# A change to a kernel

A Trainium2 kernel in raw Bass. Each change is traced through the code before it is run; then its result is given, and at the end why.

## The inputs

The reference program's inputs, by name, type and shape:

~~~text
L0_attn_hidden_states: float32 [1, 4096, 256]
L0_attn_position_embeddings: float32 [25, 256]
L0_attn_Wq: float32 [256, 256]
L0_attn_Wk: float32 [256, 256]
L0_attn_Wv: float32 [256, 256]
L0_attn_Wpost: float32 [256, 256]
L0_attn_Wrel: float32 [256, 256]
L0_attn_per_dim_scale: float32 [32]
L0_ffn_norm_weight: float32 [256]
L0_ffn_router_weight: float32 [8, 256]
L0_ffn_gate_up_weight: float32 [8, 1408, 256]
L0_ffn_down_weight: float32 [8, 256, 704]
L0_ffn_residual_alpha: float32 []
~~~

## The kernel

This version passes the check below. Parts that the changes do not touch are left out, as marked.

~~~python
from contextlib import ExitStack
import numpy as np
import concourse.bass as bass
from concourse import mybir
ALU = mybir.AluOpType
ACT = mybir.ActivationFunctionType
F32 = mybir.dt.float32
F32R = mybir.dt.float32r
I32 = mybir.dt.int32
AX_X = mybir.AxisListType.X
P = 128
T, D = 4096, 256
KD = D // P
H, DH = 8, 32
HM = 5
HC = P // DH
CHUNK, PAST = 12, 12
CTX = CHUNK + PAST
NPOS = CTX + 1
# ... lines 20 to 23 left out
GB = 9
GQ = GB * CHUNK
GK = GQ + PAST
NWIN = 3
NG = -(-(-(-T // CHUNK)) // GB)
# ... lines 29 to 33 left out
E, HID = 8, 704
TT = T // P
NB = (2 * T + E * (P - 1)) // P
NB_MIN = 2 * T // P
HALF = HID // 2
HCH = -(-HID // P)
HIDP = HCH * P
GU_COLS = KD * 2 * HID
WC = GU_COLS + HCH * D
NRING = 3
HI, LO = 0, 1
PASSES = ((HI, HI), (HI, LO), (LO, HI))
REST = HID - (HCH - 1) * P
NPC = 4
# ... lines 48 to 53 stand in the diff
TB = 8
# ... lines 55 to 72 stand in the diff
    c[:, C_ONE:C_ONE + P] = 1.0
    c[:, C_IOTA:C_IOTA + P] = p[None, :]
    blk = np.repeat(ORDER, CHUNK)
    before = blk[PAST:][None, :] - blk[:, None]
    c[:GK, C_MASK:C_MASK + GQ] = (before >= 0) & (before <= 1)
    c[:, C_TOK:C_TOK + TT] = P * np.arange(TT)[None, :] + p[:, None] + 1
    c[:, C_OOB] = OOB + 1 + p
    c[:, C_BLK:C_BLK + NB] = P * np.arange(NB)[None, :]
    c[:, C_EXP:C_EXP + E] = np.arange(E)[None, :]
    row = (blk + 1) * CHUNK + np.tile(np.arange(CHUNK), GB + 1)
    c[row, C_IN + np.arange(GK)] = 1.0
    c[np.arange(GK), C_OUT + np.roll(row, -PAST)] = 1.0
    key = np.arange(GK)
# ... lines 86 to 92 stand in the diff
            n = 4 * int(np.prod(shape[1:]))
            if at is None:
                at = cursor[0]
                cursor[0] += -(-n // 32) * 32
            return nc.alloc_sbuf_tensor_at(name, shape, dt, offset=at)
        def sem(name):
            return ctx.enter_context(nc.semaphore(name))
        psum = ctx.enter_context(nc.psum_tensor("psum", [P, 8, 512], F32))
        const = sb("const", [P, NC])
        att_w = sb("att_w", [P, 2, KD, D])
        WQ, WK = range(2)
        vp_w = sb("vp_w", [P, 2, 2, KD, D], F32R)
        WV, WP = range(2)
        rel_bd = sb("rel_bd", [P, KD, HC, NPOS])
        q_scale = sb("q_scale", [P, 8])
        gat_i = sb("gat_i", [P, NB], I32)
        sca_i = sb("sca_i", [P, NB], I32)
        slot_w = sb("slot_w", [P, NB])
        blk_slot = sb("blk_slot", [1, NB], I32)
# ... lines 112 to 133 stand in the diff
        sizes = dict(win=(NWIN + 1) * D, xnT=2 * KD * GK, qT=4 * KD * GQ, kT=4 * KD * GK, bd=2 * H * NPOS,
# ... lines 135 to 145 stand in the diff
        kT = at["kT"].rearrange("p (b k n) -> p b k n", b=4, k=KD)
        v1 = at["v1"].rearrange("p (b h n) -> p b h n", b=5, h=H)
        bd = at["bd"].rearrange("p (b n h) -> p b n h", b=2, h=H)
        spread = at["rep"].rearrange("p (b h n) -> p b h n", b=2, h=H)
        relT = at["relT"].rearrange("p (b k n) -> p b k n", b=2, k=KD)
        shifted = at["shb"].rearrange("p (b a n h) -> p b a n h", b=2, h=H, a=2)
        ex = at["ex"].rearrange("p (b h n) -> p b h n", b=2, h=H)
        o_sb = at["o"].rearrange("p (h n) -> p h n", h=H)
        res = at["res"].rearrange("p (b d) -> p b d", b=2)
        xv = sb("xv", [P, 2, KD, GK], F32R)
        oT_hi = sb("oT_hi", [P, KD, GK], F32R)
        oT_lo = sb("oT_lo", [P, KD, GK], F32R)
        xT = sb("xT", [P, 2, 2, KD, P], F32R, at=arena_at)
        hT = sb("hT", [P, 2, 2, HCH, P], F32R, at=arena_at + 4 * 4 * KD * P)
# ... lines 160 to 165 stand in the diff
        small = sb("small", [P, 8, TT])
        e8 = sb("e8", [P, 8, E])
        e8i = sb("e8i", [P, 3, E], I32)
        sl_i = sb("sl_i", [P, 4, TT], I32)
        al = sb("al", [P, 2])
        be = spare[0:1, 0:3, :].rearrange("p a n -> p (a n)")[:, 0:NB * E].rearrange("p (n e) -> p n e", e=E)
        bef = sb("bef", [1, 4, NB])
        rden = sb("rden", [P, H])
        tab = spare[:, 13, 0:3 * NB].rearrange("p (a n) -> p a n", n=NB)
# ... lines 175 to 187 stand in the diff
        s_vpw = sem("s_vpw")
        s_vph = sem("s_vph")
# ... lines 190 to 193 left out
        s_raw = [sem(f"s_raw{i}") for i in range(NST)]
        s_hi = sem("s_hi")
        s_spl = sem("s_spl")
        s_wst = [sem(f"s_wst{i}") for i in range(PCS)]
        s_w = sem("s_w")
        s_st = sem("s_st")
        s_rt = sem("s_rt")
# ... lines 201 to 210 stand in the diff
        s_ea = sem("s_ea")
        s_cnt = sem("s_cnt")
# ... lines 213 to 218 left out
        s_win = [sem(f"s_win{i}") for i in range(NWIN + 1)]
# ... lines 220 to 224 left out
        s_stok = sem("s_stok")
        s_t = sem("s_t")
        s_te = sem("s_te")
        s_q = sem("s_q")
# ... lines 229 to 239 left out
        s_ex = sem("s_ex")
# ... lines 241 to 253 left out
        s_g = [sem(f"s_g{i}") for i in range(NXG)]
        s_xt = sem("s_xt")
# ... lines 256 to 259 left out
        s_sg = sem("s_sg")
        s_h = sem("s_h")
# ... lines 262 to 268 left out
        TPS = 4
        S_R = TT // TPS + 1
        S_HOT = S_R + 5
        S_OH = S_R + 11
        NBAT = 2 * TT // TB
# ... lines 274 to 280 stand in the diff
            return min((g + 1) * GQ, T) - g * GQ
        def stores(g, b):
            return sum(i % 2 == b for i in range(g + 1))
# ... lines 284 to 296 stand in the diff
                eng.wait_ge(s_xn, t + 1)
            else:
                eng.wait_ge(s_xnd, t - XND + 1)
        def logit_tiles(s):
            return range(TPS * (s - 1), TPS * s) if 1 <= s and TPS * s <= TT else range(0)
# ... lines 302 to 314 stand in the diff
            while t0 < end:
                n = min(end, (t0 // P + 1) * P) - t0
                rows.append((t0 // P, t0 % P, t0 - (g * GQ - PAST), n))
                t0 += n
            return rows
        def windows(g):
            return sum(len(near_rows(i)) if i < NWIN else 1 for i in range(g + 1) if window(i) == window(g))
# ... lines 322 to 329 left out
        def _(sp):
            def load_part(i):
                first, last = PARTS[i]
                sp.dma_start(x_all[:, first:last, :], tile_rows(x, i)).then_inc(s_x[i], 16)
# ... lines 334 to 340 stand in the diff
            for i, w in enumerate((wv, wpost)):
                sp.dma_start(vp_raw[:, i, :, :], w.rearrange("(k p) e -> p k e", p=P)).then_inc(s_vpw, 16)
            load_part(2)
            sp.dma_start(pos_s[:, :, :], pos_t.rearrange("(k p) e -> p k e", p=P)).then_inc(s_rb, 16)
            sp.dma_start(wrel_s, wrel.rearrange("(k p) e -> p k e", p=P)).then_inc(s_rb, 16)
            sp.dma_start(rt_w[:, 0, :, :], router_t.rearrange("(k p) e -> p k e", p=P)).then_inc(s_small, 16)
            for k in range(KD):
                sp.dma_start(nwp[:, k:k + 1], norm_w[:, k * P:(k + 1) * P].rearrange("a p -> p a")).then_inc(s_small, 16)
            sp.dma_start(al[:, 0:1], alpha.to_broadcast([P, 1])).then_inc(s_small, 16)
            sp.wait_ge(s_ini, 6)
            for g in range(NWIN):
                for tile, first, row, n in near_rows(g):
                    sp.wait_ge(s_xn, tile + 1)
                    sp.dma_start(win[row:row + n, window(g), :], xn_all[first:first + n, tile, :]).then_inc(
# ... lines 355 to 357 left out
            def rows_stored(done, g):
                for i, (first, last) in enumerate(PARTS):
                    if max(g * GQ - PAST, 0) < last * P and (g + 1) * GQ > first * P:
                        sp.wait_ge(done[i], 16)
            def load_window(g):
                b = window(g)
                if b < NWIN:
                    sp.wait_ge(s_t, g - NWIN + 1)
# ... lines 366 to 372 stand in the diff
                sp.dma_start(xw[PAST:PAST + tokens(g), g % NXW, :], x[g * GQ:g * GQ + tokens(g), :]).then_inc(
                    s_xr[g % NXW], 16)
            def flat_out(g):
                sp.wait_ge(s_bde, g + 1)
                sp.dma_start(bd_d[g], bd[0:GQ, g % 2, :, :].rearrange("q n h -> q (n h)")).then_inc(s_bdw[g % 2], 16)
            def shift_in(g):
                b = g % 2
                sp.wait_ge(s_bdw[b], 16 * (g // 2 + 1))
                if g >= 2:
                    sp.wait_ge(s_rep, g - 1)
                src = bd_d[g].rearrange("(n c) f -> n (c f)", c=CHUNK)[:, 0:CHUNK * CTX * H].rearrange(
# ... lines 384 to 386 left out
                sp.dma_start(dst[0:r, 0:half], src[0:NODD, :, half:2 * half]).then_inc(s_band[b], 16)
                sp.dma_start(dst[0:r, half:2 * half], src[0:NODD, :, 0:half]).then_inc(s_band[b], 16)
                sp.dma_start(dst[r:GQ, :], src[NODD:GB]).then_inc(s_band[b], 16)
            def load_expert(e, i):
                sp.wait_ge(s_w, 1 + 16 * ((e - NRING) * LPE + i))
                half, cols = i // NPC, slice(i % NPC * PC, (i % NPC + 1) * PC)
                sp.dma_start(w_ring[:, e % NRING, half, cols].bitcast(F32), w_split[e, :, half, cols]).then_inc(s_w, 16)
            load_x(0)
            load_x(1)
            for s in range(NG + NSTEP):
# ... lines 397 to 402 left out
                if 5 <= s:
                    g = s - 5
                    sp.wait_ge(s_r2, g + 1)
                    sp.dma_start(out[g * GQ:g * GQ + tokens(g), :], res[PAST:PAST + tokens(g), g % 2, :]).then_inc(
# ... lines 407 to 409 left out
            sp.wait_ge(s_tab, 7)
            for i in range(PCS):
                sp.wait_ge(s_wst[i], 16 * split_stores(NSPL + i))
            for e in range(NRING, E):
                done = sp.value_load(first_blk[0:1, e - 2:e - 1], min_val=1, max_val=NB)
                sp.wait_ge(s_dn, done)
                for i in range(LPE):
                    load_expert(e, i)
            sp.wait_ge(s_w, 1 + 16 * (E - NRING) * LPE)
            for i in range(2):
# ... lines 420 to 428 stand in the diff
                pool.tensor_tensor(xw[0:GK, g % NXW, :], xw[0:GK, g % NXW, :], win[0:GK, window(g), :],
                                   ALU.add).then_inc(s_xs, 1)
            def split(n):
                e, cols = piece(n)
                hi, lo = w_ring[:, split_slot(e), HI, cols], w_ring[:, split_slot(e), LO, cols]
                pool.wait_ge(s_hi, n + 1)
                pool.tensor_tensor(lo, raw[:, n % NST, :], hi.bitcast(F32), ALU.subtract).then_inc(s_spl, 1)
                if e >= NRING:
                    pool.wait_ge(s_spl, n + 1)
                    pool.dma_start(w_split[e, :, :, cols], w_ring[:, split_slot(e), :, cols].bitcast(F32)).then_inc(
# ... lines 439 to 447 stand in the diff
            pool.memset(win[:, NWIN, :], 0.0).then_inc(s_ini, 1)
            pool.memset(v1[:, :, :, DH:HV], 1.0).then_inc(s_ini, 1)
            pool.memset(o_sb[:, :, :], 0.0).then_inc(s_ini, 1)
            pool.memset(spread[:, :, :, :], 0.0).then_inc(s_ini, 1)
            pool.memset(xw[:, :, :], 0.0).then_inc(s_ini, 1)
            pool.wait_ge(s_vph, 1)
            pool.tensor_tensor(vp_w[:, LO, :, :, :], vp_raw[:, :, :, :], vp_w[:, HI, :, :, :].bitcast(F32),
                               ALU.subtract).then_inc(s_vpl, 1)
# ... lines 456 to 462 stand in the diff
                if s < NG:
                    add_x(s)
                if 0 <= s - 3 < NG:
                    g = s - 3
                    pool.wait_ge(s_ex, g + 1)
# ... lines 468 to 477 stand in the diff
                pool.wait_ge(s_y, b + 1)
                pool.wait_ge(s_sc, 16 * b)
                pool.indirect_dma_start(
                    out=out, out_offset=bass.IndirectOffsetOnAxis(ap=sca_i[:, b:b + 1], axis=0),
                    in_=y[:, b % 2, :], in_offset=None, bounds_check=T - 1, oob_is_err=False,
# ... lines 483 to 494 left out
        def _(act):
            act.wait_ge(s_qs, 1)
            act.activation(q_scale[:, 3:4], q_scale[:, 2:3], ACT.Exp, scale=-1.0).then_inc(s_ea, 1)
            act.wait_ge(s_qs, 2)
            act.activation(q_scale[:, 5:6], q_scale[:, 4:5], ACT.Ln).then_inc(s_ea, 1)
            def deviation(i):
                first, last = CHUNKS[i]
                act.wait_ge(s_st, i + 1)
                act.activation(small[:, 0, first:last], small[:, 1, first:last], ACT.Sqrt).then_inc(s_sq, 1)
            def normalise(first, last):
                for t in range(first, last):
                    act.activation(xn_all[:, t, :], x_all[:, t, :], ACT.Identity, bias=small[:, 6, t:t + 1],
                                   scale=small[:, 2, t:t + 1]).then_inc(s_xn, 1)
            def store_xn(i):
                first, last = PARTS[i]
# ... lines 510 to 524 stand in the diff
            def normed_evac(t):
                act.wait_ge(s_nt, t + 1)
                if t >= 2:
                    act.wait_ge(s_lg, t - 1)
                act.activation(nrmT[:, t % 2, :, :], psum[:, 4, D:2 * D].rearrange("p (k n) -> p k n", k=KD),
# ... lines 530 to 542 stand in the diff
                act.activation(w_ring[:, split_slot(e), HI, cols], raw[:, n % NST, :], ACT.Copy).then_inc(s_hi, 1)
            for i in range(2):
                deviation(i)
                act.wait_ge(s_nb, i + 1)
# ... lines 547 to 550 left out
            def round_x(b):
                act.wait_ge(s_xt, b + 1)
# ... lines 553 to 556 left out
                for k in range(KD):
                    ins = act.activation(xT[:, b % 2, HI, k, :], psum[:, x_bank(b), k * P:(k + 1) * P], ACT.Copy,
                                         scale=nwp[:, k:k + 1])
                ins.then_inc(s_xte, 1)
            def evac_x(g):
# ... lines 562 to 566 left out
                act.activation(xnT[:, g % 2, :, :], turned, ACT.Copy).then_inc(s_te, 1)
            def repeat(g):
# ... lines 569 to 573 left out
                act.activation(spread[0:GQ, g % 2, :, 0:CTX],
                               shifted[0:GQ, g % 2, :, :, :].rearrange("p a n h -> p h (a n)"), ACT.Copy).then_inc(s_rep, 1)
            act.wait_ge(s_qs, 3)
# ... lines 577 to 584 stand in the diff
                    deviation(2)
                if s == 3:
# ... lines 587 to 589 left out
                if s == S_R + 1:
                    act.wait_ge(s_ra, 1)
                    act.activation(tile8(2), tile8(1), ACT.Exp).then_inc(s_ea, 1)
                if 0 <= s - 3 < NG:
                    g = s - 3
                    act.wait_ge(s_s, g + 1)
                    sc = psum[0:GK, 0:HC, 0:KD * GQ]
                    act.activation(sc, sc, ACT.Tanh, scale=1.0 / SOFTCAP).then_inc(s_th, 1)
                    act.wait_ge(s_th, g + 1)
                    if g >= 2:
# ... lines 600 to 605 stand in the diff
                    repeat(s - 2)
                if s < NG:
# ... lines 608 to 610 left out
                    if s >= 5:
# ... lines 612 to 623 stand in the diff
                        act.wait_ge(s_s, s - 3)
# ... lines 625 to 630 stand in the diff
                        load_raw(n)
# ... lines 632 to 639 stand in the diff
            def silu(b):
                act.wait_ge(s_gt, b + 1)
# ... lines 642 to 648 stand in the diff
                    act.wait_ge(s_dn, b - 1)
# ... lines 650 to 657 left out
        def _(dve):
# ... lines 659 to 663 left out
            def row(i, shape):
# ... lines 665 to 670 stand in the diff
            dve.wait_ge(s_ea, 1)
# ... lines 672 to 683 left out
            dve.tensor_scalar(q_scale[:, 0:1], q_scale[:, 6:7], float(Q_SCALE), None, ALU.mult).then_inc(s_qs, 1)
# ... lines 685 to 695 left out
            def spread_of(i):
# ... lines 697 to 700 left out
                dve.scalar_tensor_tensor(out=small[:, 6, c], in0=mean[:, c], scalar=-1.0, in1=small[:, 2, c],
                                         op0=ALU.mult, op1=ALU.mult).then_inc(s_nb, 1)
            def token_scale():
# ... lines 704 to 707 left out
                dve.reciprocal(s_tok[:, :], small[:, 3, :]).then_inc(s_stok, 1)
# ... lines 709 to 711 left out
            def layernorm(t):
                dve.tensor_scalar(xn_all[:, t, :], x_all[:, t, :], mean[:, t:t + 1], small[:, 2, t:t + 1],
                                  ALU.subtract, ALU.mult).then_inc(s_xnd, 1)
            dve.wait_ge(s_small, 16 * 4)
            dve.tensor_tensor(rt_w[:, 1, :, :], rt_w[:, 0, :, :],
                              nwp[:, :].rearrange("p (k a) -> p k a", a=1).to_broadcast([P, KD, E]),
                              ALU.mult).then_inc(s_rtw, 1)
# ... lines 719 to 723 left out
            def routing():
                dve.wait_ge(s_lg, TT)
                dve.wait_ge(s_stok, 1)
# ... lines 727 to 779 left out
                dve.tensor_scalar(in_use[:, 0:1], e8i[0:1, 1, E - 1:E], 7, None, ALU.logical_shift_right).then_inc(s_tab, 1)
                dve.tensor_scalar(in_use[:, 1:2], e8i[0:1, 1, E - 1:E], 3, None, ALU.logical_shift_right).then_inc(s_tab, 1)
# ... lines 782 to 807 left out
                dve.tensor_scalar(blk_load[:, :], bef[:, 3, :], 16.0 * LPE, 1.0, ALU.mult, ALU.add).then_inc(s_tab, 1)
# ... lines 809 to 816 left out
                for j in range(NBAT):
# ... lines 818 to 825 left out
                    dve.tensor_tensor(ohb[j % 2][:, :, 0, :], ohb[j % 2][:, :, 0, :],
                                      per(const[:, C_TOK + t:C_TOK + t + TB], NB), ALU.mult).then_inc(s_oh, 1)
                yield
                dve.wait_ge(s_inv, 2 * TT)
# ... lines 830 to 833 left out
                link(dve.tensor_scalar(tab[:, 2, :], tab[:, 0, :], 0.0, const[:, C_OOB:C_OOB + 1], ALU.is_equal,
                                       ALU.mult))
# ... lines 836 to 838 left out
            def hidden(b):
                dve.wait_ge(s_up, b + 1)
# ... lines 841 to 850 stand in the diff
                    ins = dve.scalar_tensor_tensor(out=xT[:, b % 2, LO, k, :], in0=psum[:, x_bank(b), k * P:(k + 1) * P],
                                                   scalar=nwp[:, k:k + 1], in1=xT[:, b % 2, HI, k, :].bitcast(F32),
                                                   op0=ALU.mult, op1=ALU.subtract)
                ins.then_inc(s_xtl, 1)
            route = routing()
            def rest_v(g):
                dve.wait_ge(s_te, g + 1)
# ... lines 858 to 860 left out
            for s in range(NG + NSTEP):
# ... lines 862 to 867 left out
                if 0 <= s - 4 < NG:
# ... lines 869 to 871 left out
                    dve.reciprocal(rden[0:GQ, :], pv[:, :, DH:HV].rearrange("p h n -> p (h n)")).then_inc(s_rc, 1)
# ... lines 873 to 875 left out
                    dve.tensor_tensor(o_sb[0:GQ, :, :], pv[:, :, 0:DH],
                                      rden[0:GQ, :].rearrange("p (h n) -> p h n", n=1).to_broadcast([GQ, H, DH]),
                                      ALU.mult).then_inc(s_o, 1)
                if 0 <= s - 3 < NG:
                    g = s - 3
                    dve.wait_ge(s_ex, g + 1)
                    dve.tensor_tensor(ex[0:GK, g % 2, HM:H, :], ex[0:GK, g % 2, HM:H, :],
                                      mask.rearrange("p (a n) -> p a n", a=1).to_broadcast([GK, H - HM, GQ]),
                                      ALU.mult).then_inc(s_mkd, 1)
# ... lines 885 to 901 left out
                if 0 <= s - 2 < NG:
# ... lines 903 to 906 left out
                    dve.tensor_copy(relT[:, g % 2, :, :],
                                    psum[:, 3, 0:KD * GQ].rearrange("p (k n) -> p k n", k=KD)).then_inc(s_rte, 1)
                if s + 1 < NG:
                    rest_v(s + 1)
                if s < NG:
# ... lines 912 to 914 left out
                    dve.tensor_scalar(kT[:, s % 4, :, :], psum[:, 1, 0:KD * GK].rearrange("p (k n) -> p k n", k=KD),
                                      float(K_SCALE), None, ALU.mult).then_inc(s_ke, 1)
# ... lines 917 to 919 left out
                    dve.tensor_copy(bd[0:GQ, s % 2, :, :],
                                    psum[0:GQ, 5, D:D + H * NPOS].rearrange("p (h n) -> p n h", h=H)).then_inc(s_bde, 1)
# ... lines 922 to 932 left out
            def rest_h(b):
# ... lines 934 to 938 left out
                dve.tensor_copy(hT[REST:P, b % 2, HI, HCH - 1, :],
                                hT[REST:P, b % 2, LO, HCH - 1, :].bitcast(F32)).then_inc(s_htb, 1)
            def weigh(b):
# ... lines 942 to 944 left out
                dve.tensor_scalar(y[:, b % 2, :], psum[:, 6, 0:D], slot_w[:, b:b + 1], None, ALU.mult).then_inc(s_y, 1)
# ... lines 946 to 951 left out
        @block.tensor
# ... lines 953 to 958 stand in the diff
                    pe.wait_ge(s_nte, u + 1)
                    if u == 0:
                        pe.wait_ge(s_rtw, 1)
                    for k in range(KD):
                        ins = mm(psum[:, 4, u * E:(u + 1) * E], nrmT[:, u % 2, k, :], rt_w[:, 1, k, :], k == 0, k == KD - 1)
                    ins.then_inc(s_lg, 1)
# ... lines 965 to 971 stand in the diff
                hot = spare[:, 12, :]
                mm(psum[:, 4, 0:TT * E], tri, hot, True, True).then_inc(s_cnt, 1)
                mm(psum[:, 4, TT * E:2 * TT * E], ones, hot, True, True).then_inc(s_cnt, 1)
# ... lines 975 to 980 left out
            def turn(g):
                pe.wait_ge(s_win[window(g)], 16 * windows(g))
                if g:
                    pe.wait_ge(s_te, g)
                    pe.wait_ge(s_xvl, g)
# ... lines 986 to 992 stand in the diff
                pe.wait_ge(s_g[b % NXG], 16 * (b // NXG + 1))
# ... lines 994 to 997 left out
                    pe.wait_ge(s_ve, NG)
# ... lines 999 to 1005 stand in the diff
                slots[b] = pe.value_load(blk_slot[0:1, b:b + 1], min_val=0, max_val=NRING - 1)
                pe.wait_ge(s_xtl, b + 1)
                for j in (0, 1, 2, 3) if b else (2, 3, 0, 1):
                    if b and j == 0:
                        pe.wait_ge(s_sg, b)
                    if b and j == 2:
                        pe.wait_ge(s_h, b)
                    if not b and j == 2:
                        pe.wait_ge(s_ex, NG)
                    for k in range(KD):
                        for px, pw in PASSES:
                            first = (k * 2 * HID) + j * HALF
# ... lines 1018 to 1025 left out
            def turn_h(b):
                pe.wait_ge(s_h, b + 1)
                if b:
# ... lines 1029 to 1036 stand in the diff
                pe.wait_ge(s_htb, b + 1)
                if b:
                    pe.wait_ge(s_y, b)
                slot = slots[b] if b < NB_MIN else pe.value_load(blk_slot[0:1, b:b + 1], min_val=0, max_val=NRING - 1)
                for c in range(HCH):
                    for ph, pw in PASSES if c < HCH - 1 else PASSES[:2]:
                        first = GU_COLS + c * D
# ... lines 1044 to 1047 left out
            def values(g):
                pe.wait_ge(s_mkd, g + 1)
                pe.wait_ge(s_ve, g + 1)
                if g:
                    pe.wait_ge(s_ote, g)
                for h in (*range(HM, H), *range(HM)):
                    if h == 0:
                        pe.wait_ge(s_mk, g + 1)
                    head = HC * (h % KD) + h // KD
                    ins = mm(psum[0:GQ, 6, head * HV:(head + 1) * HV], ex[0:GK, g % 2, h, :], v1[0:GK, g % 5, head, :],
                             True, True)
                ins.then_inc(s_pv, 1)
# ... lines 1060 to 1068 left out
            def scores(g):
                if g:
                    pe.wait_ge(s_ex, g)
                pe.wait_ge(s_qe, min(g + 3, NG))
                pe.wait_ge(s_rte, g + 1)
                pe.wait_ge(s_te, min(g + 4, NG))
# ... lines 1075 to 1080 left out
                for k in range(KD):
                    for i in range(HC):
                        r = slice(DH * i, DH * (i + 1))
                        ins = mm(psum[0:GK, i, k * GQ:(k + 1) * GQ], kT[r, g % 4, k, :], qT[r, g % 4, k, :], False, k == KD - 1)
                ins.then_inc(s_s, 1)
            def turn_biases(g):
                pe.wait_ge(s_rep, g + 1)
# ... lines 1088 to 1121 stand in the diff
                    pe.wait_ge(s_bde, s)
                    pe.wait_ge(s_ve, s)
                pe.wait_ge(s_xvl, s + 1)
                for k in range(KD):
                    for px, pw in PASSES:
                        ins = mm(psum[0:GK, 5, 0:D], xv[:, px, k, :], vp_w[:, pw, WV, k, :],
                                 k == 0 and (px, pw) == PASSES[0], k == KD - 1 and (px, pw) == PASSES[-1])
                ins.then_inc(s_v, 1)
            def biases(s):
                pe.wait_ge(s_qe, s + 1)
                pe.wait_ge(s_ve, s + 1)
                for k in range(KD):
# ... lines 1134 to 1140 stand in the diff
                for k in range(KD):
                    ins = mm(psum[:, 3, m * NPOS:(m + 1) * NPOS], wrel_s[:, k, m * P:(m + 1) * P], pos_s[:, k, :],
# ... lines 1143 to 1147 left out
            for s in range(NG + NSTEP):
                if s == NG + 3:
                    pe.wait_ge(s_spl, NSPL - 1)
                    gate_up(0)
# ... lines 1152 to 1157 stand in the diff
                if lt:
                    logits(lt[0])
                if s == S_R:
                    logits(TT)
                if 0 <= s - 4 < NG:
# ... lines 1163 to 1170 stand in the diff
                    turn_out(s - 4)
                if 0 <= s - 2 < NG:
                    turn_biases(s - 2)
# ... lines 1174 to 1182 stand in the diff
                    pe.wait_ge(s_qs, 3 + KD * HC)
                if s < NG:
# ... lines 1185 to 1191 stand in the diff
            pe.wait_ge(s_spl, NSPL)
            blocks = pe.value_load(in_use[0:1, 0:1], min_val=NB_MIN, max_val=NB)
# ... lines 1194 to 1204 left out
def kernel(**inputs):
# ... lines 1206 to 1211 left out
    arrays = {
# ... lines 1213 to 1219 left out
        "dim_scale": np.ascontiguousarray(arr("L0_attn_per_dim_scale").reshape(DH, 1)),
        "norm_w": np.ascontiguousarray(arr("L0_ffn_norm_weight").reshape(1, D)),
        "router_t": turned(arr("L0_ffn_router_weight"), 1, 0),
        "w_raw": weights(arr("L0_ffn_gate_up_weight"), arr("L0_ffn_down_weight")),
        "alpha": np.ascontiguousarray(arr("L0_ffn_residual_alpha").reshape(1, 1)),
        "const": constants(),
# ... lines 1226 to 1233 stand in the diff
    program(nc, *args)
    r = _run(nc, [{"in_" + n: a for n, a in arrays.items()}], core_ids=[0])
    return r.results[0]["out"].reshape(1, T, D)
~~~

## The check

Each version is built for the chip and then run in the instruction-level simulator with its race detector on. The run must end, and the outputs must be finite and agree with the reference within bounds. A version can fail by a data race, a semaphore race, a deadlock, NaN or inf, wrong values, a read of memory that it has not written, or a refusal by the build. The simulator fills memory that was never written with NaN and refuses most reads of bytes that still belong to an earlier tile. The race detector takes semaphore waits and drains, with what follows from them, as order. Queue order serves between TensorE's matmuls and transposes, except in the row-tile case below; on another engine it does not order a compute instruction's write after an earlier compute instruction's read, whatever the distance. It also counts as data races, when nothing orders them, two engines on one PSUM bank and 32-partition quadrant, reads included; two matmuls from different row tiles of one tiling mode into one bank and quadrant; and two Pool instructions in which different Q7 cores both read or both write the same 16 partitions, the cores being counted from each operand's start partition. A wait on an engine's compute instruction covers its earlier compute instructions. Most reads of SBUF or PSUM bytes last written under another tensor's name are refused, padding included.

## Change 1, to the kernel above

~~~diff
--- before.py
+++ after.py
@@ -48,6 +48,7 @@
 PC = WC // NPC
 NST = 4
 NXG = 5
+DX = D + 4
 NXW = 7
 LPE = 2 * NPC
 PCS = 2 * NPC
@@ -55,18 +56,19 @@
 NSTEP = 5
 OOB = 2 * T
 ALPHA_LO, ALPHA_HI = -0.5, 2.0
-C_ID, C_TRI, C_ONE, C_IOTA = 0, P, 2 * P, 3 * P
-C_MASK = 4 * P
+C_TRI, C_ONE, C_IOTA = 0, P, 2 * P
+C_MASK = 3 * P
 C_TOK = C_MASK + GQ
 C_OOB = C_TOK + TT
 C_BLK = C_OOB + 1
 C_EXP = C_BLK + NB
-C_IN = C_EXP + E
+C_REP = C_EXP + E
+NC = C_REP + GK
+C_ID = NC
+C_IN = C_ID + P
 C_OUT = C_IN + GK
-C_REP = C_OUT + GK
-NC = C_REP + GK
 def constants():
-    c = np.zeros((P, NC), np.float32)
+    c = np.zeros((P, C_OUT + GK), np.float32)
     p = np.arange(P)
     c[:, C_ID:C_ID + P] = np.eye(P)
     c[:, C_TRI:C_TRI + P] = p[:, None] < p[None, :]
@@ -86,7 +88,7 @@
     c[:, C_REP:C_REP + GK] = (p % DH)[:, None] == (key // HK * CHUNK + key % CHUNK)[None, :]
     return c
 def program(nc, x, pos_t, wq, wk, wv, wpost, wrel, dim_scale, norm_w, router_t, w_raw, alpha, const_d,
-            xn_d, nrm_d, bd_d, w_split, out):
+            xn_d, bd_d, w_split, out):
     with ExitStack() as ctx:
         cursor = [-(-nc.sbuf_base // 32) * 32]
         def sb(name, shape, dt=F32, at=None):
@@ -112,22 +114,28 @@
         blk_load = sb("blk_load", [1, NB], I32)
         first_blk = sb("first_blk", [1, E], I32)
         in_use = sb("in_use", [1, 2], I32)
-        xg = sb("xg", [P, NXG, D])
-        ident = const[:, C_ID:C_ID + P]
+        xg_at = cursor[0]
+        xg = sb("xg", [P, NXG, DX])
         tri = const[:, C_TRI:C_TRI + P]
         ones = const[:, C_ONE:C_ONE + P]
         iota = const[:, C_IOTA:C_IOTA + P]
         mask = const[0:GK, C_MASK:C_MASK + GQ]
         keys_of = const[:, C_REP:C_REP + GK]
-        perm_in = const[0:GK, C_IN:C_IN + GK]
-        perm_out = const[0:GK, C_OUT:C_OUT + GK]
+        turns = sb("turns", [P, P + 2 * GK], F32R)
+        xg_m = sb("xg_m", [P, NXG, DX], F32R, at=xg_at)
+        ident_m = turns[:, 0:P]
+        perm_in = turns[0:GK, P:P + GK]
+        perm_out = turns[0:GK, P + GK:P + 2 * GK]
         ring_at = cursor[0]
         w_ring = sb("w_ring", [P, NRING, 2, WC], F32R)
         raw_at = cursor[0]
         raw = sb("raw", [P, NST, PC])
+        turns_raw = sb("turns_raw", [P, P + 2 * GK], at=raw_at + 4 * 2 * KD * D * 4)
         vp_raw = sb("vp_raw", [P, 2, KD, D], at=raw_at)
         xn_all = sb("xn_all", [P, TT, D], at=ring_at)
+        xn_m = sb("xn_m", [P, TT, D], F32R, at=ring_at)
         x_all = sb("x_all", [P, TT, D], at=ring_at + 2 * 2 * WC * 4)
+        spare_at = cursor[0]
         spare = sb("spare", [P, 15, D])
         def tile8(i):
             return spare[:, i, :].rearrange("p (t e) -> p t e", e=E)
@@ -135,11 +143,16 @@
                      shb=2 * H * CTX, rep=2 * H * DH, relT=2 * KD * GQ, v1=5 * H * HV, ex=2 * H * GQ, xw=NXW * D, o=D, res=2 * D)
         arena_at = cursor[0]
         arena = sb("arena", [P, sum(sizes.values())])
-        at, off = {}, 0
+        arena_m = sb("arena_m", [P, sum(sizes.values())], F32R, at=arena_at)
+        at, at_m, off = {}, {}, 0
         for name, n in sizes.items():
             at[name] = arena[:, off:off + n]
+            at_m[name] = arena_m[:, off:off + n]
             off += n
         win = at["win"].rearrange("p (b d) -> p b d", b=NWIN + 1)
+        win_m = at_m["win"].rearrange("p (b d) -> p b d", b=NWIN + 1)
+        o_m = at_m["o"].rearrange("p (h n) -> p h n", h=H)
+        spread_m = at_m["rep"].rearrange("p (b h n) -> p b h n", b=2, h=H)
         xw = at["xw"].rearrange("p (b d) -> p b d", b=NXW)
         xnT = at["xnT"].rearrange("p (b k n) -> p b k n", b=2, k=KD)
         qT = at["qT"].rearrange("p (b k n) -> p b k n", b=4, k=KD)
@@ -160,6 +173,7 @@
         assert 4 * KD * P + 4 * HCH * P <= sum(list(sizes.values())[:list(sizes).index("rep")])
         sg = spare[:, 0:6, :].rearrange("p t n -> p (t n)")[:, 0:2 * HID].rearrange("p (b n) -> p b n", b=2)
         hb = spare[:, 6:12, :].rearrange("p t n -> p (t n)")[:, 0:2 * HIDP].rearrange("p (b n) -> p b n", b=2)
+        hb_m = sb("hb_m", [P, 2, HIDP], F32R, at=spare_at + 6 * D * 4)
         y = spare[:, 12:14, :]
         mv = sb("mv", [P, TT, 2])
         st6 = spare[:, 13, 0:TT * 6].rearrange("p (t n) -> p t n", n=6)
@@ -175,13 +189,15 @@
         rt_w = sb("rt_w", [P, 2, KD, E])
         nwp = sb("nwp", [P, KD])
         s_tok = sb("s_tok", [P, TT])
-        wrel_s = xg[:, 0:2, :]
+        wrel_s = xg[:, 0:2, 0:D]
         pos_s = xg[:, 2, 0:KD * NPOS].rearrange("p (k n) -> p k n", k=KD)
         nrmT = spare[:, 8:10, :].rearrange("p a (k n) -> p a k n", k=KD)
         oh = spare[:, 0:8, :].rearrange("p (b a) n -> p b (a n)", b=2).rearrange("p b (t n) -> p b t n", n=P)
         ohb = [t.rearrange("p a n -> p (a n)")[:, 0:TB * 2 * NB].rearrange("p (t a n) -> p t a n", a=2, n=NB)
                for t in (spare[:, 8:13, :], xg)]
         s_const = sem("s_const")
+        s_turns = sem("s_turns")
+        s_tr = sem("s_tr")
         s_dim = sem("s_dim")
         s_small = sem("s_small")
         s_attw = sem("s_attw")
@@ -201,10 +217,9 @@
         s_sq = sem("s_sq")
         s_xn = sem("s_xn")
         s_xnd = sem("s_xnd")
-        s_nrm = sem("s_nrm")
         s_ra = sem("s_ra")
         s_xnst = [sem(f"s_xnst{i}") for i in range(5)]
-        s_nrmst = sem("s_nrmst")
+        s_sst = sem("s_sst")
         s_nt = sem("s_nt")
         s_nte = sem("s_nte")
         s_lg = sem("s_lg")
@@ -274,7 +289,6 @@
         XCH = TT // 4
         X0 = XCH // 2
         PARTS = [(0, X0), (X0, XCH)] + [(i * XCH, (i + 1) * XCH) for i in range(1, TT // XCH)]
-        NRT = 4
         def window(g):
             return g % NWIN if g < NG - 1 else NWIN
         def tokens(g):
@@ -284,13 +298,11 @@
         def piece(n):
             return E - 1 - n // NPC, slice(n % NPC * PC, (n % NPC + 1) * PC)
         def split_slot(e):
-            return e if e < NRING else e % 2
+            return e if e < NRING else 1 if e >= E - 2 else e % 2
         def split_stores(n):
             return sum(piece(m)[0] >= NRING for m in range(n % PCS, n, PCS))
         NSPL = E * NPC
         CHUNKS = [(0, X0), (X0, XCH), (XCH, 2 * XCH), (2 * XCH, TT)]
-        S_N = 3
-        NPS = 4
         XND = XCH
         def normalised(eng, t):
             if t < XND:
@@ -302,13 +314,13 @@
         def late_tiles(s):
             return range(XCH, 2 * XCH) if s == 1 else range(2 * XCH + 4 * (s - 3), 2 * XCH + 4 * (s - 2)) if 3 <= s <= 6 else ()
         def pieces(s):
-            n = s - 4 if s < 8 else s - 7 if s >= 11 else -1
+            n = s - 3
             return range(n, n + 1) if 0 <= n < NSPL else range(0)
         def x_bank(b):
             return {0: 4, 1: 5}.get(b, 7)
         def tile_rows(dram, i):
             first, last = PARTS[i]
-            return dram[first * P:last * P, :].rearrange("(t p) d -> p t d", p=P)
+            return dram[first * P:last * P, 0:D].rearrange("(t p) d -> p t d", p=P)
         def near_rows(g):
             t0 = g * GQ - PAST if g else 0
             end, rows = g * GQ + GQ, []
@@ -334,7 +346,8 @@
             load_part(0)
             for i in range(HC):
                 sp.dma_start(q_scale[DH * i:DH * (i + 1), 1:2], dim_scale).then_inc(s_dim, 16)
-            sp.dma_start(const[:, :], const_d).then_inc(s_const, 16)
+            sp.dma_start(turns_raw[:, :], const_d[:, C_ID:C_OUT + GK]).then_inc(s_tr, 16)
+            sp.dma_start(const[:, :], const_d[:, 0:NC]).then_inc(s_const, 16)
             load_part(1)
             for i, w in enumerate((wq, wk)):
                 sp.dma_start(att_w[:, i, :, :], w.rearrange("(k p) e -> p k e", p=P)).then_inc(s_attw, 16)
@@ -366,7 +379,7 @@
                     sp.wait_ge(s_xs, g - NWIN + 1)
                 rows_stored(s_xnst, g)
                 sp.dma_start(win[0:PAST + tokens(g), b, :],
-                             xn_d[g * GQ - PAST:g * GQ + tokens(g), :]).then_inc(s_win[b], 16)
+                             xn_d[g * GQ - PAST:g * GQ + tokens(g), 0:D]).then_inc(s_win[b], 16)
             def load_x(g):
                 if g >= NXW:
                     sp.wait_ge(s_r2, g - NXW + 1)
@@ -420,9 +433,6 @@
                 sp.wait_ge(s_out[i], 16 * stores(NG - 1, i))
         @block.gpsimd
         def _(pool):
-            def normed(t):
-                normalised(pool, t)
-                pool.tensor_scalar(x_all[:, t, :], xn_all[:, t, :], s_tok[:, t:t + 1], None, ALU.mult).then_inc(s_nrm, 1)
             def add_x(g):
                 pool.wait_ge(s_xr[g % NXW], 16 * (g // NXW + 1))
                 pool.wait_ge(s_win[window(g)], 16 * windows(g))
@@ -439,9 +449,9 @@
                         s_wst[n % PCS], 16)
             def gather(b):
                 if b >= NXG:
-                    pool.wait_ge(s_xt, b - NXG + 1)
+                    pool.wait_ge(s_h, b - NXG + 1)
                 pool.indirect_dma_start(
-                    out=xg[:, b % NXG, :], out_offset=None, in_=nrm_d,
+                    out=xg[:, b % NXG, :], out_offset=None, in_=xn_d,
                     in_offset=bass.IndirectOffsetOnAxis(ap=gat_i[:, b:b + 1], axis=0),
                     bounds_check=T - 1, oob_is_err=False).then_inc(s_g[b % NXG], 16)
             pool.memset(win[:, 0, :], 0.0).then_inc(s_ini, 1)
@@ -456,7 +466,9 @@
             for s in range(NG + 3):
                 if s == NG - 1:
                     pool.wait_ge(s_tab, 7)
-                    pool.wait_ge(s_nrmst, 16 * (TT // NRT))
+                    for i in range(len(PARTS)):
+                        pool.wait_ge(s_xnst[i], 16)
+                    pool.wait_ge(s_sst, 16)
                     pool.wait_ge(s_rel, 1)
                 if s >= NG - 1:
                     gather(s - (NG - 1))
@@ -468,10 +480,6 @@
                     pool.tensor_tensor(ex[0:GK, g % 2, 0:HM, :], ex[0:GK, g % 2, 0:HM, :],
                                        mask.rearrange("p (a n) -> p a n", a=1).to_broadcast([GK, HM, GQ]),
                                        ALU.mult).then_inc(s_mk, 1)
-                if s == S_N:
-                    pool.wait_ge(s_stok, 1)
-                for t in range(NPS * (s - S_N), min(NPS * (s - S_N + 1), TT)) if s >= S_N else ():
-                    normed(t)
                 for n in pieces(s):
                     split(n)
             def scatter(b):
@@ -510,15 +518,15 @@
                 normalised(act, min(last, XND) - 1)
                 normalised(act, last - 1)
                 act.dma_start(tile_rows(xn_d, i), xn_all[:, first:last, :]).then_inc(s_xnst[i], 16)
-            def store_normed(i):
-                act.wait_ge(s_nrm, (i + 1) * NRT)
-                act.dma_start(nrm_d[i * NRT * P:(i + 1) * NRT * P, :].rearrange("(t p) d -> p t d", p=P),
-                              x_all[:, i * NRT:(i + 1) * NRT, :]).then_inc(s_nrmst, 16)
+            def store_scale():
+                act.wait_ge(s_stok, 1)
+                act.dma_start(xn_d[:, D:D + 1].rearrange("(t p) a -> p (t a)", p=P), s_tok[:, :]).then_inc(s_sst, 16)
             def load_raw(n):
                 if n < NSPL:
                     e, cols = piece(n)
                     if n == 0:
                         act.wait_ge(s_vpl, 1)
+                        act.wait_ge(s_turns, 1)
                     if n >= NST:
                         act.wait_ge(s_spl, n - NST + 1)
                     act.dma_start(raw[:, n % NST, :], w_raw[e, :, cols]).then_inc(s_raw[n % NST], 16)
@@ -530,13 +538,12 @@
                                ACT.Copy).then_inc(s_nte, 1)
             def round_piece(n):
                 e, cols = piece(n)
-                if n == NPC:
+                if split_slot(e) == 0 and split_slot(piece(n - 1)[0]) != 0:
                     for i in range(len(PARTS)):
                         act.wait_ge(s_xnst[i], 16)
-                    act.wait_ge(s_nrm, TT)
                     act.wait_ge(s_nt, TT)
                 if e == 2:
-                    act.wait_ge(s_nrmst, 16 * (TT // NRT))
+                    act.wait_ge(s_xnd, TT - XND)
                 if n >= PCS:
                     act.wait_ge(s_wst[n % PCS], 16 * split_stores(n))
                 act.wait_ge(s_raw[n % NST], 16 * (n // NST + 1))
@@ -577,8 +584,6 @@
             evac_x(0)
             for s in range(NG + NSTEP):
                 lt = logit_tiles(s)
-                for n in pieces(s - 1):
-                    load_raw(n + NST)
                 for n in pieces(s):
                     round_piece(n)
                 if s == 1:
@@ -600,6 +605,8 @@
                         act.wait_ge(s_pv, g - 1)
                     act.activation(ex[0:GK, g % 2, :, :].rearrange("p (i h) n -> p i (h n)", i=HC), sc, ACT.Exp,
                                    scale=SOFTCAP).then_inc(s_ex, 1)
+                for n in pieces(s - 1):
+                    load_raw(n + NST)
                 if lt:
                     normed_evac(lt[0])
                 if 0 <= s - 2 < NG:
@@ -612,12 +619,10 @@
                         act.wait_ge(s_pv, s - 4)
                     act.activation(v1[0:GK, s % 5, :, 0:DH], psum[0:GK, 5, 0:D].rearrange("p (h n) -> p h n", h=H),
                                    ACT.Copy).then_inc(s_ve, 1)
-                if lt:
-                    normed_evac(lt[1])
                 if s + 1 < NG:
                     evac_x(s + 1)
                 if lt:
-                    normed_evac(lt[2])
+                    normed_evac(lt[1])
                 if s < NG:
                     act.wait_ge(s_q, s + 1)
                     if s >= 4:
@@ -625,6 +630,7 @@
                     act.activation(qT[:, s % 4, :, :], psum[:, 0, 0:KD * GQ].rearrange("p (k n) -> p k n", k=KD),
                                    ACT.Copy, scale=q_scale[:, 0:1]).then_inc(s_qe, 1)
                 if lt:
+                    normed_evac(lt[2])
                     normed_evac(lt[3])
                 if s == 0:
                     for n in range(NST):
@@ -632,8 +638,8 @@
                 for i in range(2, len(PARTS)):
                     if s == (2, 5, 7)[i - 2]:
                         store_xn(i)
-                if 0 <= s - S_N - 1 < TT // NRT:
-                    store_normed(s - S_N - 1)
+                if s == S_R:
+                    store_scale()
                 if s == NG:
                     act.wait_ge(s_xs, NG)
                     round_x(0)
@@ -642,7 +648,7 @@
                 if b >= 2:
                     act.wait_ge(s_h, b - 1)
                 act.activation(sg[:, b % 2, :].rearrange("p (a n) -> p a n", a=2), psum[:, 0:2, 0:HALF],
-                               ACT.Silu).then_inc(s_sg, 1)
+                               ACT.Silu, scale=xg[:, b % NXG, D:D + 1]).then_inc(s_sg, 1)
             def round_h(b):
                 act.wait_ge(s_ht, b + 1)
                 if b >= 2:
@@ -665,6 +671,8 @@
                 return small[:, i, :].rearrange("p (t a) -> p t a", a=1).to_broadcast(shape)
             S8 = [P, TT, E]
             link(dve.memset(rel_bd[:, :, :, :], 0.0))
+            dve.wait_ge(s_tr, 16)
+            dve.tensor_copy(turns[:, :], turns_raw[:, :]).then_inc(s_turns, 1)
             dve.wait_ge(s_dim, 16 * HC)
             link(dve.tensor_scalar(q_scale[:, 6:7], q_scale[:, 1:2], -1.0, None, ALU.mult))
             dve.tensor_tensor(q_scale[:, 2:3], q_scale[:, 1:2], q_scale[:, 6:7], ALU.max).then_inc(s_qs, 1)
@@ -841,10 +849,13 @@
                 dve.wait_ge(s_sg, b + 1)
                 if b >= 2:
                     dve.wait_ge(s_ht, b - 1)
-                dve.tensor_tensor(hb[:, b % 2, 0:HID].rearrange("p (a n) -> p a n", a=2), psum[:, 2:4, 0:HALF],
-                                  sg[:, b % 2, :].rearrange("p (a n) -> p a n", a=2), ALU.mult)
-                dve.tensor_tensor(hb[:, b % 2, HID:HIDP], psum[:, 3, HALF - REST:HALF], sg[:, b % 2, HID - REST:HID],
-                                  ALU.mult).then_inc(s_h, 1)
+                scale = xg[:, b % NXG, D:D + 1]
+                dve.scalar_tensor_tensor(out=hb[:, b % 2, 0:HID].rearrange("p (a n) -> p a n", a=2),
+                                         in0=psum[:, 2:4, 0:HALF], scalar=scale,
+                                         in1=sg[:, b % 2, :].rearrange("p (a n) -> p a n", a=2),
+                                         op0=ALU.mult, op1=ALU.mult)
+                dve.scalar_tensor_tensor(out=hb[:, b % 2, HID:HIDP], in0=psum[:, 3, HALF - REST:HALF], scalar=scale,
+                                         in1=sg[:, b % 2, HID - REST:HID], op0=ALU.mult, op1=ALU.mult).then_inc(s_h, 1)
             def rest_x(b):
                 dve.wait_ge(s_xte, b + 1)
                 for k in range(KD):
@@ -953,6 +964,8 @@
         def _(pe):
             def mm(out_ap, lhs, rhs, first, last):
                 return pe.matmul(out_ap, lhs, rhs, start=first, stop=last)
+            def moved(out_ap):
+                return out_ap.bitcast(F32R)
             def logits(t):
                 if t >= 1:
                     u = t - 1
@@ -965,7 +978,7 @@
                 if t < TT:
                     normalised(pe, t)
                     for k in range(KD):
-                        ins = pe.transpose(psum[:, 4, D + k * P:D + (k + 1) * P], xn_all[:, t, k * P:(k + 1) * P], ident)
+                        ins = pe.transpose(moved(psum[:, 4, D + k * P:D + (k + 1) * P]), xn_m[:, t, k * P:(k + 1) * P], ident_m)
                     ins.then_inc(s_nt, 1)
             def count():
                 pe.wait_ge(s_cnt, 1)
@@ -986,7 +999,7 @@
                 if g >= 4:
                     pe.wait_ge(s_ex, g - 3)
                 for k in range(KD):
-                    ins = pe.matmul(psum[:, 2, k * GK:(k + 1) * GK], win[0:GK, window(g), k * P:(k + 1) * P], perm_in,
+                    ins = pe.matmul(moved(psum[:, 2, k * GK:(k + 1) * GK]), win_m[0:GK, window(g), k * P:(k + 1) * P], perm_in,
                                     start=True, stop=True, is_transpose=True)
                 ins.then_inc(s_t, 1)
             def turn_x(b):
@@ -999,7 +1012,8 @@
                 if b == 2:
                     pe.wait_ge(s_r2, NG)
                 for k in range(KD):
-                    ins = pe.transpose(psum[:, x_bank(b), k * P:(k + 1) * P], xg[:, b % NXG, k * P:(k + 1) * P], ident)
+                    ins = pe.transpose(moved(psum[:, x_bank(b), k * P:(k + 1) * P]), xg_m[:, b % NXG, k * P:(k + 1) * P],
+                                       ident_m)
                 ins.then_inc(s_xt, 1)
             slots = [None] * NB
             def gate_up(b):
@@ -1029,8 +1043,8 @@
                     pe.wait_ge(s_hta, b)
                     pe.wait_ge(s_htb, b)
                 for c in range(HCH):
-                    ins = pe.transpose(psum[:, 4 + c // 3, (c % 3) * P:(c % 3 + 1) * P], hb[:, b % 2, c * P:(c + 1) * P],
-                                       ident)
+                    ins = pe.transpose(moved(psum[:, 4 + c // 3, (c % 3) * P:(c % 3 + 1) * P]),
+                                       hb_m[:, b % 2, c * P:(c + 1) * P], ident_m)
                 ins.then_inc(s_ht, 1)
             def down(b):
                 pe.wait_ge(s_hta, b + 1)
@@ -1088,34 +1102,38 @@
                 if g:
                     pe.wait_ge(s_ex, g)
                 for k in range(KD):
-                    ins = pe.transpose(psum[:, 3, k * GQ:(k + 1) * GQ],
-                                       spread[0:GQ, g % 2, HC * k:HC * (k + 1), :].rearrange("p h n -> p (h n)"),
-                                       ident[0:GQ, 0:GQ])
+                    ins = pe.transpose(moved(psum[:, 3, k * GQ:(k + 1) * GQ]),
+                                       spread_m[0:GQ, g % 2, HC * k:HC * (k + 1), :].rearrange("p h n -> p (h n)"),
+                                       ident_m[0:GQ, 0:GQ])
                 ins.then_inc(s_rt2, 1)
             def turn_out(g):
                 pe.wait_ge(s_o, g + 1)
                 for k in range(KD):
-                    ins = pe.matmul(psum[:, 6, k * GK:(k + 1) * GK],
-                                    o_sb[0:GK, HC * k:HC * (k + 1), :].rearrange("p h n -> p (h n)"), perm_out,
+                    ins = pe.matmul(moved(psum[:, 6, k * GK:(k + 1) * GK]),
+                                    o_m[0:GK, HC * k:HC * (k + 1), :].rearrange("p h n -> p (h n)"), perm_out,
                                     start=True, stop=True, is_transpose=True)
                 ins.then_inc(s_ot, 1)
-            def queries_keys(s):
-                src = xnT[:, s % 2, :, :]
+            def queries(s):
                 pe.wait_ge(s_te, s + 1)
                 if s:
                     pe.wait_ge(s_qe, s)
+                if s >= 3:
+                    pe.wait_ge(s_ex, s - 2)
+                for m in range(KD):
+                    for k in range(KD):
+                        ins = mm(psum[:, 0, m * GQ:(m + 1) * GQ], att_w[:, WQ, k, m * P:(m + 1) * P],
+                                 xnT[:, s % 2, k, PAST:GK], k == 0, k == KD - 1)
+                ins.then_inc(s_q, 1)
+            def keys(s):
+                pe.wait_ge(s_te, s + 1)
+                if s:
                     pe.wait_ge(s_ke, s)
                 if s >= 3:
                     pe.wait_ge(s_ex, s - 2)
                 for m in range(KD):
                     for k in range(KD):
-                        ins = mm(psum[:, 0, m * GQ:(m + 1) * GQ], att_w[:, WQ, k, m * P:(m + 1) * P],
-                                 src[:, k, PAST:GK], k == 0, k == KD - 1)
-                ins.then_inc(s_q, 1)
-                for m in range(KD):
-                    for k in range(KD):
                         ins = mm(psum[:, 1, m * GK:(m + 1) * GK], att_w[:, WK, k, m * P:(m + 1) * P],
-                                 src[:, k, :], k == 0, k == KD - 1)
+                                 xnT[:, s % 2, k, :], k == 0, k == KD - 1)
                 ins.then_inc(s_k, 1)
             def rows_v(s):
                 if s:
@@ -1134,7 +1152,7 @@
                     ins = mm(psum[0:GQ, 5, D + k * HC * NPOS:D + (k + 1) * HC * NPOS], qT[:, s % 4, k, :],
                              rel_bd[:, k, :, :].rearrange("p h n -> p (h n)"), True, True)
                 ins.then_inc(s_bd, 1)
-            pe.wait_ge(s_const, 16)
+            pe.wait_ge(s_turns, 1)
             turn(0)
             pe.wait_ge(s_rb, 32)
             for m in range(KD):
@@ -1152,6 +1170,8 @@
                 if s == S_HOT:
                     count()
                 tables(s - S_OH - 1)
+                if s == 3:
+                    pe.wait_ge(s_const, 16)
                 if 0 <= s - 3 < NG:
                     scores(s - 3)
                 lt = logit_tiles(s)
@@ -1163,8 +1183,6 @@
                     values(s - 4)
                 if s < NG:
                     rows_v(s)
-                if lt:
-                    logits(lt[1])
                 if 0 <= s - 5 < NG:
                     project(s - 5)
                 if 0 <= s - 4 < NG:
@@ -1174,9 +1192,13 @@
                 if s + 1 < NG:
                     turn(s + 1)
                 if lt:
+                    logits(lt[1])
+                if s < NG:
+                    queries(s)
+                if lt:
                     logits(lt[2])
                 if s < NG:
-                    queries_keys(s)
+                    keys(s)
                 if lt:
                     logits(lt[3])
                 if s == 0:
@@ -1185,7 +1207,6 @@
                     biases(s)
                 if s == NG:
                     pe.wait_ge(s_tab, 7)
-                    pe.wait_ge(s_nrmst, 16 * (TT // NRT))
                     turn_x(0)
                 if s == NG + 3:
                     turn_x(1)
@@ -1226,8 +1247,7 @@
     }
     nc = _bacc.Bacc("TRN2", target_bir_lowering=False, num_devices=1)
     args = [nc.dram_tensor("in_" + n, a.shape, mybir.dt.from_np(a.dtype), kind="ExternalInput").ap() for n, a in arrays.items()]
-    args.append(nc.dram_tensor("xn_d", (T, D), F32, kind="Internal").ap())
-    args.append(nc.dram_tensor("nrm_d", (T, D), F32, kind="Internal").ap())
+    args.append(nc.dram_tensor("xn_d", (T, DX), F32, kind="Internal").ap())
     args.append(nc.dram_tensor("bd_d", (NG, GQ, NPOS * H), F32, kind="Internal").ap())
     args.append(nc.dram_tensor("w_split", (E, P, 2, WC), F32, kind="Internal").ap())
     args.append(nc.dram_tensor("out", (T, D), F32, kind="ExternalOutput").ap())
~~~

### Trace

1. The hunks in the diff's order.
- `DX = D + 4` is new. Const columns are reordered: the identity and both permutations leave `const` for `turns`.
- `nrm_d` goes, and `xg` rows grow to 260 words.
- New F32R names lie over old bytes: `xg_m`, `xn_m`, `arena_m`, `hb_m`. `turns_raw` starts inside `raw`.
- Semaphores `s_turns`, `s_tr`, `s_sst` come; `s_nrm`, `s_nrmst` go.
- `split_slot` and `pieces` change.
- SP loads `turns_raw` and a shorter `const`, and reads `xn_d[..., 0:D]`.
- Pool drops `normed`; the gather reads `xn_d` and waits on `s_h`.
- ACT adds `store_scale`, changes the waits of `round_piece`, moves the evacuations and scales the Silu.
- DVE fills `turns` and scales `hidden`.
- PE transposes read the F32R names; `queries_keys` is split in two and the const wait moves to s == 3.
- `xn_d` becomes (T, DX).

2. Does the const split stay in range? GK = 120, so `turns` has 128 + 240 = 368 columns, the number `const` loses. The DRAM slice `C_ID:C_OUT + GK` is also 368 wide. SBUF growth is only 5 * 4 * 4 = 80 bytes, for `xg`, before rounding up to 32. The sizes agree.

3. Does `turns_raw` hit a neighbour? WC = 2816 + 1536 = 4352 and PC = 1088, so `raw` has 17408 bytes per partition. `turns_raw` starts at 16384 and has 1472 bytes, so it ends at 17856, which is 448 bytes into `spare` slot 0. `vp_raw` takes only the first 4096 bytes of `raw`. `load_raw(0)` has `act.wait_ge(s_turns, 1)`, which protects the part inside `raw`. Routing's writes to the low slots of `spare` follow `dve.wait_ge(s_lg, TT)`, and the logits follow PE's wait on `s_turns`. That closes the routing writes. Earlier users of slot 0 are not visible.

4. Do the reused `xg` views fit? NB = 9208 // 128 = 71, and `ohb` needs 8 * 2 * 71 = 1136 words of 1300. `wrel_s` is cut to `0:D`, and `pos_s` needs 50 words. All fit.

5. Is the gather's slot reuse covered now that the scale column has later readers? Block b takes slot b % 5. The gather of block 5 waits `s_h >= 1`, which DVE's last `hidden(0)` instruction raises. That instruction follows `s_sg >= 1`, so the Silu's scale read is covered too, and the transpose came before it. For block 6 the wait is `s_h >= 2`. This closes.

6. Is the scale column written before the gather? `store_scale` waits on `s_stok` and writes `xn_d[:, D:D+1]` with `s_sst` += 16. Pool waits for `s_sst` 16 and for every `s_xnst`. Columns 0 to 255 and 256 are therefore ready. What writes columns 257 to 259? Nothing shown does: `tile_rows` cuts to `0:D` and `store_scale` writes one column. The gather nevertheless moves `xg[:, b % NXG, :]`, all 260 words, out of `xn_d`. It reads three never-written words per row. No arithmetic operand uses them, so only the rule about reading unwritten memory is at stake.

7. Who writes the F32R operands, and under which name? `turns` is written by `dve.tensor_copy(turns[:, :], turns_raw[:, :])`, and `turns_raw` by its own DMA. Both are sound, and PE waits on `s_turns`.
The first transpose is `turn(0)`. It reads `win_m[0:GK, window(g), ...]`, a view of `arena_m`. The bytes were written through `win[row:row + n, window(g), :]` and `pool.memset(win[:, 0, :], 0.0)`, and `win` is a view of `arena`. No instruction writes under the name `arena_m`.
The rule of the check refuses a read of bytes last written under another tensor's name. `arena_m` is a separate allocation at the same address, not a bitcast of `arena`.

8. Do the other aliases show the same? `xn_m` is read by `logits(t)` and written as `xn_all`. `xg_m` is read by `turn_x` and written as `xg`. `hb_m` is read by `turn_h` and written as `spare`. In the earlier version, overlaid names such as `vp_raw`, `xT` and `hT` are each written under the name that is read, and type changes go through `.bitcast`. The finding holds from the first window onward, at g = 0, whatever the schedule.

9. Are the transposes legal? Input, identity and output are all 4-byte F32R. The Trainium skill's PSUM page has transposes writing the input dtype uncast, and `moved` bitcasts PSUM to match. Each target stays in one bank: `turn_h` uses 3 * 128 columns, `turn` 240. No refusal follows from the printed lines.

10. Does the new `split_slot` keep the store of a piece ahead of its overwrite? Experts 7, 6, 5, 4, 3 now map to slots 1, 1, 1, 0, 1. Piece n = 0 (e = 7) fills slot 1, cols 0:1088, and Pool's DMA stores it with `s_wst[0]` += 16. Piece n = 4 (e = 6) writes the same HI columns. `if n >= PCS` with PCS = 8 skips the store wait. The remaining wait, `s_raw[0] >= 32`, follows `load_raw(4)` and its `s_spl >= 1`, which covers the subtraction but not the store's read.
Piece n = 8 (e = 5) waits `s_wst[0] >= 16`, which covers piece 0 but not piece 4, whose store raises `s_wst[4]`. The old slots 1, 0, 1 gave distance 8 and matched PCS. This is an unordered DMA read against an ACT write, met from s = 7.

11. Are slots 0 and 2 free in time? Slot 0 is first taken at n = 12, where the condition fires and waits on all `s_xnst` and `s_nt >= TT`. Slot 2 at e = 2 waits `s_xnd >= TT - XND`, covering DVE's reads of `x_all`; ACT's own reads are covered through the `s_xnst` waits. These close.

12. Does the split of `queries` and `keys` lose a wait? Each keeps `s_te` and `s_ex`; `queries` has `s_qe` and `keys` has `s_ke`. The const wait at s == 3 precedes `scores(0)`, the first shown use of `keys_of`; `tri` and `ones` come at S_HOT. This closes.

13. Weighing. Two faults stand. The store race of step 10 is real but arises at s = 7, with the fourth piece after the first. The cross-name read of step 7 occurs on every schedule in the prologue, in `turn(0)`, before any weight piece. The unwritten gather columns of step 6 point the same way, later. The forecast is a refused read of another tensor's bytes, with the data race as the second possibility.

Verdict before the run: it reads memory that it has not written, or goes out of bounds (chance of passing: 4 in 100).

### Result

The version was refused by the build.

~~~text
ValueError: Your last dimension for xn_d ap.ap=[[260, 128], [33280, 32]] isn't contiguous! This results in O(n) DMAs for 1 element each. Fix or silence with `dma_start(..., allow_slow_non_contiguous=True)` or `with nc.allow_non_contiguous_dma(reason=...)`, which add [1, 1] padding
  line 1254, in kernel: program(nc, *args)
  line 502, in program: @block.scalar
  line 642, in _: store_scale()
  line 523, in store_scale: act.dma_start(xn_d[:, D:D + 1].rearrange("(t p) a -> p (t a)", p=P), s_tok[:, :]).then_inc(s_sst, 16)
~~~

## Trying a fix

The message names the `xn_d` side of `store_scale`. `D:D + 1` keeps one word of a 260-word row; `p (t a)` makes partitions step 260, count 128, and tiles step 128 * 260 = 33280, count 32, as the last dimension. Change 1 introduced this by moving the scale into the rows. One repair is to store runs along a row. Storing all four extra words provides them and also fills the columns of step 6. The source can sit in `xg` slot 4: its columns 128 to 255 are words 1168 to 1295, beyond `ohb`'s 1136, and `gather(4)` follows Pool's `s_sst` wait. No other printed DMA ends in a strided dimension. Step 10's missing store wait stands behind the refusal and is added: piece n - 4 when it used the same slot.

~~~diff
--- before.py
+++ after.py
@@ -190,4 +190,5 @@
         nwp = sb("nwp", [P, KD])
         s_tok = sb("s_tok", [P, TT])
+        tok_rows = xg[:, NXG - 1, P:P + TT * (DX - D)].rearrange("p (t a) -> p t a", a=DX - D)
         wrel_s = xg[:, 0:2, 0:D]
         pos_s = xg[:, 2, 0:KD * NPOS].rearrange("p (k n) -> p k n", k=KD)
@@ -520,6 +521,6 @@
                 act.dma_start(tile_rows(xn_d, i), xn_all[:, first:last, :]).then_inc(s_xnst[i], 16)
             def store_scale():
-                act.wait_ge(s_stok, 1)
-                act.dma_start(xn_d[:, D:D + 1].rearrange("(t p) a -> p (t a)", p=P), s_tok[:, :]).then_inc(s_sst, 16)
+                act.wait_ge(s_stok, 2)
+                act.dma_start(xn_d[:, D:DX].rearrange("(t p) a -> p t a", p=P), tok_rows).then_inc(s_sst, 16)
             def load_raw(n):
                 if n < NSPL:
@@ -545,4 +546,6 @@
                 if e == 2:
                     act.wait_ge(s_xnd, TT - XND)
+                if n >= NPC and split_slot(piece(n - NPC)[0]) == split_slot(e):
+                    act.wait_ge(s_wst[(n - NPC) % PCS], 16 * split_stores(n - NPC + PCS))
                 if n >= PCS:
                     act.wait_ge(s_wst[n % PCS], 16 * split_stores(n))
@@ -715,4 +718,7 @@
                 dve.wait_ge(s_sq, len(CHUNKS) + 1)
                 dve.reciprocal(s_tok[:, :], small[:, 3, :]).then_inc(s_stok, 1)
+                dve.wait_ge(s_stok, 1)
+                dve.tensor_copy(tok_rows, s_tok[:, :].rearrange("p (t a) -> p t a", a=1).to_broadcast(
+                    [P, TT, DX - D])).then_inc(s_stok, 1)
             for i in range(2):
                 tile_stats(*CHUNKS[i])
~~~

The stored side now ends in four adjacent words, so the refusal should go, and every gathered word is written. No SBUF is added. The new `s_stok` count of 2 orders the copy before the DMA. The added `s_wst` wait orders pieces 4 to 11 after the stores they overwrite. The main risk is step 7: the F32R names may be refused when `turn(0)` reads `win_m`. Left-out uses of `xg` slot 4 are a smaller one. Chance of passing: 45 in 100.

The patched version passed the check.

The run confirms that the whole patch passes the check; it was not run on a chip. Contiguous four-word runs cure what the build refused. The `s_wst` wait and the filling of step 6's columns were not tested alone, so neither is proven needed. The F32R names remain and pass, so the main risk that the forecast named did not arise. The patch adds a copy on DVE and stores four copies of each scale.

## Why change 1 failed

The deciding rule comes from the message: in a raw Bass kernel like this one, the build refuses a DMA whose last dimension is not contiguous, unless the call or its context explicitly allows it. The Trainium skill's DMA page gives the cost behind it: a strided last dimension lowers to one descriptor per element. Before the change, the DRAM stores of the normalised rows ended in whole rows, which are contiguous.

The objection concerns efficiency. The refused pattern names each element once and stays inside `xn_d`.

Step 10's gap has a rule of its own: a wait on the subtraction does not cover the read by the store DMA that follows it. That DMA's completion semaphore does. The old slots put two pieces in the same place at least eight pieces apart, which the wait on `s_wst[n % PCS]` covered.

On a chip. The build refuses this version, so no program exists and nothing reaches a chip.

The trace in hindsight. Step 6 went wrong where it said that "only the rule about reading unwritten memory is at stake". It read this store, checking the semaphores and the column range but never forming the access pattern. The slice and the rearrange were enough to find the refusal before any run.

Steps 7 and 8 took the F32R aliases for a certain refusal. The patched version keeps `win_m`, `xn_m`, `xg_m` and `hb_m`, still written under other names, and passes, so that forecast was false. No message shows how the checker treats these names.

Step 10's race was not run, but the printed waits support it: piece 4 overwrites piece 0's columns in slot 1 with no wait on `s_wst[0]`. The patched version adds that wait. It also fills step 6's three unwritten words per gathered row, whose effect on the check was not run either. Step 13 ranked simulator faults without considering a refusal of this DMA.

To carry over. When a change adds a DMA or alters the access pattern of one, as with a single column of a wider DRAM tensor, write out the [step, count] pairs after the rearrange. In a raw Bass kernel, check that a last dimension of more than one element, unless it is a source's broadcast, steps by 1, or that the call or its context explicitly allows otherwise. Do this before tracing its semaphores.
